# Carrying the last mantissa bit through the two-half-float node table: an added split stage, a restore stage on fetched rows, and a new schedule for both

A Trainium2 kernel in raw Bass, reviewed for correctness before it was run.

## The reference

~~~python
import numpy as np
import jax
import jax.numpy as jnp
def _softmax(x, axis=-1):
    return jax.nn.softmax(x, axis=axis)
def _gelu(x):
    return jax.nn.gelu(x, approximate=True)
def _silu(x):
    return jax.nn.silu(x)
def _sigmoid(x):
    return jax.nn.sigmoid(x)
def _layernorm(x, axis=-1, eps=1e-05):
    m = jnp.mean(x, axis=axis, keepdims=True)
    v = jnp.var(x, axis=axis, keepdims=True)
    return (x - m) / jnp.sqrt(v + eps)
def _scatter_add(tgt, idx, src, axis=0):
    return tgt.at[idx].add(src)
def _segment_sum(src, seg, n):
    return jax.ops.segment_sum(src, seg, n)
kernel_name = 'mk_gnn_preln_d1_gnn_r8_e1dc40'
def setup_inputs(seed: int=0):
    np.random.seed(seed)
    _w = jnp.asarray
    def _rec_inputs():
        import jax
        import jax.numpy as jnp
        _gk = jax.random.key(seed)
        x = -0.000202 + 1 * jax.random.normal(jax.random.fold_in(_gk, 1), (12500, 128), jnp.float32)
        src = jax.random.randint(jax.random.fold_in(_gk, 2), (200000,), 0, 12500, jnp.int32)
        dst = jax.random.randint(jax.random.fold_in(_gk, 3), (200000,), 0, 12500, jnp.int32)
        _o = jnp.argsort(dst, stable=True)
        src = src[_o]
        dst = dst[_o]
        edge_attr_128 = -8.16379e-05 + 0.999858 * jax.random.normal(jax.random.fold_in(_gk, 12), (200000, 128), jnp.float32)
        edge_weight = jax.random.uniform(jax.random.fold_in(_gk, 13), (200000,), jnp.float32, 0.0, 0.999998)
        return (x, src, dst, edge_attr_128, edge_weight)
    x, src, dst, edge_attr_128, edge_weight = _rec_inputs()
    def _L0_gnn_setup():
        import jax, jax.numpy as jnp
        import numpy as np
        N_NODES = 6250
        N_EDGES = 100000
        D = 128
        EPS = 1e-12
        key = jax.random.key(seed)
        ks = jax.random.split(key, 12)
        s = 1.0 / np.sqrt(D)
        return {'node_features': jax.random.normal(ks[0], (N_NODES, D), jnp.float32), 'edge_features': jax.random.normal(ks[1], (N_EDGES, D), jnp.float32), 'src': jax.random.randint(ks[2], (N_EDGES,), 0, N_NODES, jnp.int32), 'dst': jax.random.randint(ks[3], (N_EDGES,), 0, N_NODES, jnp.int32), 'edge_weight_raw': jax.random.uniform(ks[4], (N_EDGES,), jnp.float32), 'W_pool': jax.random.normal(ks[5], (D, D), jnp.float32) * s, 'b_pool': jnp.zeros((D,), jnp.float32), 'W1_self': jax.random.normal(ks[6], (D, D), jnp.float32) * s, 'W1_neigh': jax.random.normal(ks[7], (D, D), jnp.float32) * s, 'b1': jnp.zeros((D,), jnp.float32), 'W2_self': jax.random.normal(ks[8], (D, D), jnp.float32) * s, 'W2_neigh': jax.random.normal(ks[9], (D, D), jnp.float32) * s, 'b2': jnp.zeros((D,), jnp.float32)}
    _L0_gnn_all = _L0_gnn_setup()
    _L0_gnn_in = {k: v for k, v in _L0_gnn_all.items() if k in ('W_pool', 'b_pool', 'W1_self', 'W1_neigh', 'b1', 'W2_self', 'W2_neigh', 'b2')}
    del _L0_gnn_all
    return {'x': x, 'src': src, 'dst': dst, 'edge_attr_128': edge_attr_128, 'edge_weight': edge_weight, 'L0_gnn_W_pool': _L0_gnn_in['W_pool'], 'L0_gnn_b_pool': _L0_gnn_in['b_pool'], 'L0_gnn_W1_self': _L0_gnn_in['W1_self'], 'L0_gnn_W1_neigh': _L0_gnn_in['W1_neigh'], 'L0_gnn_b1': _L0_gnn_in['b1'], 'L0_gnn_W2_self': _L0_gnn_in['W2_self'], 'L0_gnn_W2_neigh': _L0_gnn_in['W2_neigh'], 'L0_gnn_b2': _L0_gnn_in['b2']}
def reference(x, src, dst, edge_attr_128, edge_weight, L0_gnn_W_pool, L0_gnn_b_pool, L0_gnn_W1_self, L0_gnn_W1_neigh, L0_gnn_b1, L0_gnn_W2_self, L0_gnn_W2_neigh, L0_gnn_b2):
    import jax
    import jax.numpy as jnp
    def _L0_gnn_ref(node_features, edge_features, src, dst, edge_weight_raw, W_pool, b_pool, W1_self, W1_neigh, b1, W2_self, W2_neigh, b2):
        import jax, jax.numpy as jnp
        import numpy as np
        N_NODES = 6250
        N_EDGES = 100000
        D = 128
        EPS = 1e-12
        N = node_features.shape[0]
        deg = jax.ops.segment_sum(jnp.ones_like(edge_weight_raw), dst, num_segments=N)
        wsum = jax.ops.segment_sum(edge_weight_raw, dst, num_segments=N)
        w = edge_weight_raw / jnp.maximum(wsum, EPS)[dst]
        feat = jax.nn.relu(node_features @ W_pool + b_pool)
        msg = feat[src] * w[:, None]
        neigh = jax.ops.segment_max(msg, dst, num_segments=N)
        neigh = jnp.where(deg[:, None] > 0, neigh, 0.0)
        rst = node_features @ W1_self + neigh @ W1_neigh + b1
        nrm = jnp.linalg.norm(rst, axis=1, keepdims=True)
        rst = rst / jnp.maximum(nrm, EPS)
        h = jax.nn.relu(rst)
        msg2 = h[src] * w[:, None]
        neigh2 = jax.ops.segment_sum(msg2, dst, num_segments=N) / jnp.maximum(deg, 1.0)[:, None]
        out = jax.nn.relu(h @ W2_self + neigh2 @ W2_neigh + b2)
        return out
    h = jnp.maximum(_layernorm(x, axis=-1), 0.0)
    x = x + _L0_gnn_ref(h, edge_attr_128, src, dst, edge_weight, L0_gnn_W_pool, L0_gnn_b_pool, L0_gnn_W1_self, L0_gnn_W1_neigh, L0_gnn_b1, L0_gnn_W2_self, L0_gnn_W2_neigh, L0_gnn_b2)
    return x
_drawn_inputs = setup_inputs
def setup_inputs(seed=0):
    import zlib
    import numpy as np
    out = dict(_drawn_inputs(seed))
    spreads = {'L0_gnn_b_pool': (0.0, 0.8), 'L0_gnn_b1': (0.0, 0.8), 'L0_gnn_b2': (0.0, 0.1)}
    factors = {'edge_weight': 8.0, 'L0_gnn_W_pool': 8.0, 'L0_gnn_W1_neigh': 8.0, 'L0_gnn_W2_neigh': 8.0}
    for name, (base, spread) in spreads.items():
        noise = np.random.default_rng([zlib.crc32(name.encode()), seed]).standard_normal(out[name].shape)
        drawn = base * np.exp(spread * noise) if base else spread * noise
        out[name] = jnp.asarray(drawn.astype(out[name].dtype))
    for name, factor in factors.items():
        out[name] = (out[name] * factor).astype(out[name].dtype)
    return out
~~~

## The kernel before

This version passed the check below.

Parts that the change does not touch are left out, as marked.

~~~python
from contextlib import ExitStack
import concourse.bass as bass
from concourse import mybir
P = 128
D = 128
N = 12500
E = 200000
NT = 98
NP = NT * P
TS = 1563
EP = TS * P
T = 16
NB = (TS + T - 1) // T
GT = 4
NGR = (NT + GT - 1) // GT
NG = 16
NX = 16
NS = 3
RW = D + 1
NRS = 3
K = 88
LOADS = [1, 1, 2, 4, 5, 6, 6]
NGX = NGR + K // GT
XAT = {128 + 5 * i: i for i in range(K)}
SEQ = [t for t in range(TS) if t not in XAT]
NJ = NT // 2
SPL = 36
SPL1 = 160
Q1 = [(0, 460, 104)] + [(0, 564 + 53 * i, 53) for i in range(18)]
Q2 = [(1, SPL + 46 * i, 46) for i in range(32)]
QUADS = Q1 + Q2
QN = len(QUADS)
K1 = len(Q1) * NJ
NPART = 2
NHOT = (8, 10)
def quad_steps(u):
    phase, t, n = QUADS[u]
    t = (t + n + 25) // 4 * 4
    while t % 16 == 8 or phase == 0 and any(t + i in XAT for i in range(4)):
        t += 4
    return range(t, t + 4)
def through(phase, t):
    return phase * TS + min(t // 4 * 4 + 4, TS)
def ends_group(t):
    return t % 4 == 3 or t == TS - 1
def quad_mul(u):
    return through(QUADS[u][0], quad_steps(u)[-1])
PICKS = {(phase, t + j * n // NJ): [] for phase, t, n in QUADS for j in range(NJ)}
for u, (phase, t, n) in enumerate(QUADS):
    for j in range(NJ):
        PICKS[phase, t + j * n // NJ].append((u, j))
SOURCES = {(phase, max(t // T - 3, 0)): u for u, (phase, t, n) in enumerate(QUADS)}
TAKEN = {(phase, t + n + 7): u for u, (phase, t, n) in enumerate(QUADS)}
READ = {(phase, t + n + 11): u for u, (phase, t, n) in enumerate(QUADS)}
SPLIT = [[(g, k) for r in range(0, NGR, w) for k in range(NPART) for g in range(r, min(r + w, NGR))] for w in (2, 4)]
SPLIT_COUNT = [{gk: 1 + [o for o in order if o[0] % 2 == gk[0] % 2].index(gk) for gk in order} for order in SPLIT]
SPLIT_STEPS = [{n: SPL1 + 4 * n for n in range(NPART * NGR)}, {n: n * 2 // 3 for n in range(NPART * NGR)}]
SPLIT_PLACES = [{t: [n for n in places if places[n] == t] for t in places.values()} for places in SPLIT_STEPS]
assert max(SPLIT_PLACES[1]) < SPL
SCALAR_LAG = 6
PAT = {(QUADS[u][0], t): (u, i) for u in range(QN) for i, t in enumerate(quad_steps(u))}
RL = 16
NGS = 2
RATE = 2.25
STEPS = (SEQ, range(TS))
def row_step(phase, m):
    b = (STEPS[phase][int(P * (m + 1) / RATE)] + 8 + T - 1) // T
    return [t for t in range(T * b + 11, T * b + 7, -1) if phase or t not in XAT][0]
ROWA = [(phase, row_step(phase, m)) for phase in range(2) for m in range((25, 26)[phase])]
NRA = [len([1 for ph, t in ROWA if ph == phase]) for phase in range(2)]
AAT = {pt: m for m, pt in enumerate(ROWA)}
NGP = 2
RLP = 32
PACE = [[28 if phase == 0 and 7 <= b < 37 else 36 for b in range(NB)] for phase in range(2)]
DUE = [[sum(pace[:b]) for b in range(NB + 1)] for pace in PACE]
def sync_step(phase, m):
    b = min(b for b in range(NB + 1) if DUE[phase][b] >= P * (m + 1)) + 1
    return [t for t in range(T * b + 8, T * b + 12) if (phase, t) not in AAT and (phase or t not in XAT)][0]
NRP = [len([b for b in range(NB - 2) if DUE[phase][b] // P < DUE[phase][b + 1] // P]) for phase in range(2)]
ROWS_SP = [(phase, sync_step(phase, m)) for phase in range(2) for m in range(NRP[phase])]
PAIR = {pt: m for m, pt in enumerate(ROWS_SP)}
ORDER = [{t: n for n, t in enumerate(steps)} for steps in STEPS]
assert all(t < TS and pt not in PAT for pt in ROWA + ROWS_SP for t in pt[1:])
FETCHED = set(ROWA) | set(ROWS_SP)
GORD = [(0, t) for t in SEQ if (0, t) not in PAT and (0, t) not in FETCHED] + \
    [(1, t) for t in range(TS) if (1, t) not in PAT and (1, t) not in FETCHED]
SLOT = {pt: n for n, pt in enumerate(GORD)}
AT = {t: n for n, t in enumerate(SEQ)}
H0 = 3
HE = 92
HS = 29
def slot_of(phase, t):
    return SLOT.get((phase, t))
def column(t):
    return XAT[t] if t in XAT else K + AT[t]
LAST = 8
BIG = 2.0 ** 126
NEG = -1.0e38
TINY = 1e-12
LOW = 2.0 ** 12
HIGH = 2.0 ** 14
ALU = mybir.AluOpType
ACT = mybir.ActivationFunctionType
F32 = mybir.dt.float32
BF16 = mybir.dt.bfloat16
F16 = mybir.dt.float16
I32 = mybir.dt.int32
TWO = 0x40000000
U8 = mybir.dt.uint8
def tiles_of(g):
    if g >= NGR:
        return range(NGR * GT + (g - NGR) * GT, NGR * GT + (g - NGR + 1) * GT)
    return range(g * GT, min(g * GT + GT, NT))
def steps_of(b):
    return range(b * T, min(b * T + T, TS))
def hist_of(b):
    early = 2 * (HS - H0)
    if b < HS:
        return [k for k in (2 * (b - H0), 2 * (b - H0) + 1) if k >= 0]
    return [k for k in range(early, NB) if HS + (k - early) * (HE - HS) // (NB - early) == b]
AHEAD = 16
OWN_FIRST, OWN_EACH = 120, 57
OWN = {OWN_FIRST + OWN_EACH * g: g for g in range(NGR + 1)}
assert max(OWN) + AHEAD < TS and OWN_FIRST > SPL + AHEAD
def own_groups(b):
    return [g for g in range(3 * b, 3 * b + 3) if 0 <= g < NGR]
# ... lines 127 to 130 left out
def build(nc, x, src, srcq, srcr, dstx, ew, w_pool, b_pool, w1s, w1n, b1, w2s, w2n, b2, out):
    feat = nc.dram_tensor("feat_tab", (NP, D), F32).ap()
    htab = nc.dram_tensor("h_tab", (NP, D), F32).ap()
    scan1 = nc.dram_tensor("scan1", (EP, RW), F32).ap()
    scan2 = nc.dram_tensor("scan2", (EP, D), F32).ap()
    own1tab = nc.dram_tensor("own1_tab", (NP, D), F32).ap()
    owntab = nc.dram_tensor("own_tab", (NP, D), F32).ap()
    codes = nc.dram_tensor("codes", (QN, 8 * P), BF16).ap()
    with ExitStack() as ctx:
        def sb(name, shape, dt=F32):
            return ctx.enter_context(nc.sbuf_tensor(name, shape, dt))
        def ps(name, shape, dt=F32):
            return ctx.enter_context(nc.psum_tensor(name, shape, dt))
        def sem(name):
            return ctx.enter_context(nc.semaphore(name))
        A = sb("A", [P, NT, D])
        AB = A[:, :, :].rearrange("p n d -> p (n d)").bitcast(F16).rearrange("p (n k d) -> p n k d", k=2, d=D)
        G = sb("G", [P, NG, D])
        GA = sb("GA", [P, NGS, D])
        GP = sb("GP", [P, NGP, D])
        IX = sb("IX", [P, P], I32)
        S = sb("S", [P, NS, T, RW])
        S2 = S[:, :, :, :].rearrange("p n t d -> p n (t d)")[:, :, 0:T * D].rearrange("p n (t d) -> p n t d", d=D)
        SR = (S, S2)
        TMP = S[:, NS - 1, :, :].rearrange("p t d -> p (t d)")[:, 0:TS]
        SRC = sb("SRC", [P, TS], I32)
        nh, nl = T * NT, T * P
        CP = sb("CP", [P, 36 * P])
        CUR = CP[:, 0:TS].bitcast(I32)
        PRV = CP[:, nh:nh + TS].bitcast(I32)
        HI = CP[:, 0:nh].bitcast(BF16).rearrange("p (k n t) -> p k n t", k=4, t=8)
        LO = CP[:, nh:nh + nl].bitcast(BF16).rearrange("p (k n t) -> p k n t", k=4, t=8)
        EW = sb("EW", [P, TS])
        M = sb("M", [P, TS])
        C = sb("C", [P, TS])
        WS = sb("WS", [P, TS])
        HL = sb("HL", [P, TS + 1])
        HB = HL[:, :].bitcast(BF16)[:, 0:TS]
        LB = HL[:, :].bitcast(BF16)[:, TS + 1:2 * TS + 1]
        U = sb("U", [P, K * D])
        XR = U[:, :].rearrange("p (k d) -> p k d", d=D)
        SE = [v[:, 0:8 * P].rearrange("p (k n) -> p k n", k=2) for v in (U, CP)]
        ROWS = [v[:, 8 * P:16 * P].rearrange("p (k n) -> p k n", k=2) for v in (U, CP)]
# ... lines 174 to 182 left out
        NR = part(NRS, GT, RW)
        NTT = part(2, GT, P)
        RST = part(3, GT, D)
        X = part(3, GT, D)
        assert at[0] + (NHOT[1] - 5) * 4 * P <= K * D and (16 + 4 * NHOT[0]) * P <= K * D
        HOT = [[U[:, a:a + 4 * P].bitcast(F16) for a in range(16 * P, (16 + 4 * NHOT[0]) * P, 4 * P)],
# ... lines 189 to 191 left out
        EH = ends[:, 0:4 * P].bitcast(BF16).rearrange("p (k n) -> p k n", k=2)
        EONE = ends[:, 4 * P:6 * P].bitcast(BF16)
        EBIG = ends[:, 6 * P:7 * P].bitcast(BF16).rearrange("p (k n) -> p k n", k=2)
        EPART = ends[:, 7 * P:7 * P + 3 * P // 2].bitcast(BF16).rearrange("p (k n) -> p k n", k=3)
        ECOL = ends[:, 9 * P:13 * P]
        EIOTA = ends[:, 13 * P:17 * P].bitcast(I32)
        ECARRY = ends[:, 13 * P:21 * P].rearrange("p (k n) -> p k n", k=2)
        BB = sb("BB", [P, D])
        nident = sb("nident", [P, P], F16)
        unscale = sb("unscale", [P, 1])
        kcode = sb("kcode", [P, NJ])
        first = S[:, 0, :, :].rearrange("p t d -> p (t d)")
        QX = first[:, 0:8 * P]
        QB = first[:, 8 * P:12 * P].bitcast(BF16)
        second = S[:, 1, :, :].rearrange("p t d -> p (t d)")
        wsq, bsq, wscale = second[:, 4 * P:5 * P], second[:, 5 * P:6 * P], second[:, 6 * P:7 * P]
        F = sb("F", [P, 3, GT, D])
        CX = sb("CX", [P, P + 1])
        W = sb("W", [P, 5, D])
        BO = [sb(f"BO{i}", [P, D]) for i in range(2)]
        ident = sb("ident", [P, P])
        upper = sb("upper", [P, P])
        ones = sb("ones", [P, P])
        nxi = sb("nxi", [P, 2], I32)
        nx = sb("nx", [P, 1])
        CN = sb("CN", [P, NGR])
# ... lines 218 to 321 left out
        s_qp = sem("s_qp")
        s_qc = sem("s_qc")
        s_x2 = [sem(f"s_xx{i}") for i in range(3)]
        s_y = sem("s_y")
        s_si = [sem(f"s_si{i}") for i in range(2)]
        s_o2 = sem("s_o2")
        s_od = sem("s_od")
        s_ac = sem("s_ac")
        s_pq = sem("s_pq")
        s_qi = sem("s_qi")
        s_qe = sem("s_qe")
        s_qs = sem("s_qs")
        s_sp = sem("s_sp")
        s_sd = [sem(f"s_sd{i}") for i in range(2)]
        s_ring = [sem(f"s_ring{i}") for i in range(3)]
        s_os = [sem(f"s_os{i}") for i in range(3)]
        s_ost = [sem(f"s_ost{i}") for i in range(3)]
        def rows(tab, g):
            n = len(tiles_of(g))
            return tab[g * GT * P:(g * GT + n) * P, :].rearrange("(j p) d -> p j d", p=P)
        def uses(slot, n, of):
            return len(range(slot, of, n))
        def all_done(eng, sems, of, times=1):
            for i, s in enumerate(sems):
                eng.wait_ge(s, 16 * uses(i, len(sems), of) * times)
        def arrived(eng, sems, i, of=0, times=1):
            n = len(sems)
            eng.wait_ge(sems[i % n], 16 * (times * uses(i % n, n, of) + i // n + 1))
        iota2 = pC[:, :].bitcast(BF16).rearrange("p (n t) -> p n t", t=8)
        def bank(g):
            return g % 2 if g < NGR else 0
        def part_of(g, k):
            r = tiles_of(g)
            a, c = r[0], r[-1] + 1
            return AB[:, a:c, k, :]
        def split_done(eng, phase, g, k):
            before = phase * NPART * len(range(g % 2, NGR, 2))
            eng.wait_ge(s_sd[g % 2], before + SPLIT_COUNT[phase][g, k])
        def split_bank(phase, g):
            bank = (pR[g % 2], (pR[0], pR[1], pM[0][:, :, :].rearrange("p a b -> p (a b)"), pC)[g % 4])[phase]
            return in_quad(bank, len(tiles_of(g)))
        def scaled(t):
            return (pT, pM)[t // 4 % 2][1][:, t % 4, :]
        def picked(phase):
            return pM[0][:, :, :].rearrange("p a b -> p (a b)"), (pR[0], pC)[phase][:, :]
        def sources(phase):
            return (pR[1], pH)[phase][:, :]
        def raw(g):
            if g >= NGR:
                return XR[:, (g - NGR) * GT:(g - NGR + 1) * GT, :]
            return A[:, g * GT:g * GT + len(tiles_of(g)), :]
        def in_quad(bank, n):
            return bank[:, 0:n * P].rearrange("p (k n) -> p k n", k=n)
        def run_end(g):
            n = len(tiles_of(g))
            return pR[g % 2][:, 0:n * P]
        def turned(g):
            return F[:, g % 3, :, :] if g >= NGR else raw(g)
        def projected(g):
            return raw(g) if g >= NGR else F[:, g % 3, 0:len(tiles_of(g)), :]
        def raw_arrived(eng, g):
            if g >= NGR:
                for i in range((g - NGR) * GT, (g - NGR + 1) * GT):
                    arrived(eng, s_xg, i)
            else:
                eng.wait_ge(s_x[max(i for i in range(len(LOADS)) if sum(LOADS[:i]) <= g)], 16)
        flat = [tab.rearrange("n d -> (n d)").bitcast(U8) for tab in (feat, htab)]
        block = ctx.enter_context(nc.Block())
        @block.sync
        def _(sp):
# ... lines 392 to 449 left out
            def fetch_rows(phase, b):
                for q in range(DUE[phase][b], min(DUE[phase][b + 1], P * NRP[phase])):
                    k, p = phase * NRP[0] + q // P, q % P
                    if p == 0 and k >= NGP:
                        ph, before = ROWS_SP[k - NGP]
                        sp.wait_ge(s_mul, ph * TS + before + 1)
                    if p % RLP == 0:
                        ahead[:] = [sp.alloc_register(f"prow{k}_{p + r}") for r in range(RLP)]
# ... lines 458 to 481 left out
            def store_own1(g):
                sp.wait_ge(s_rc, g + 1)
                if g >= 3:
                    arrived(sp, s_os, g - 3)
                sp.dma_start(rows(own1tab, g), raw(g)).then_inc(s_os[g % 3], 16)
            def load_feat(g):
                arrived(sp, s_os, g)
                if g >= 3:
                    arrived(sp, s_ring, g - 3)
                sp.dma_start(raw(g), rows(feat, g)).then_inc(s_ring[g % 3], 16)
            def load_own1(g):
                if g >= 3:
# ... lines 494 to 522 left out
        def _(pool):
            pool.memset(ident[:, :], 0.0).then_inc(s_cst, 1)
            pool.memset(ones[:, :], 1.0).then_inc(s_cst, 1)
            pool.memset(upper[:, :], 1.0).then_inc(s_cst, 1)
# ... lines 527 to 536 left out
            def edge_phase(phase):
                table = (feat, htab)[phase]
                for t in [t for ph, t in GORD if ph == phase]:
                    n = slot_of(phase, t)
                    if n >= NG:
                        ph, before = GORD[n - NG]
                        pool.wait_ge(s_mul, ph * TS + before + 1)
                    c = column(t)
                    gather(G[:, n % NG, :], table, SRC[:, c:c + 1], s_g[n % NG])
# ... lines 546 to 587 left out
        def _(act):
# ... lines 589 to 605 left out
            for i in range(NGR + 3):
# ... lines 607 to 612 left out
                if i == 13:
                    act.wait_ge(s_m, 1)
                    act.activation(C[:, :], M[:, :], ACT.Identity, scale=-NEG, bias=neg[:, 0:1]).then_inc(s_c, 1)
            ahead = []
            def fetch_row(to, phase, reg, s):
                at = act.snap(reg, donate=True)
                act.dma_start(to.bitcast(U8), flat[phase][bass.ds(at, 4 * D)].rearrange("(a d) -> a d", a=1))\
                    .then_inc(s, 16)
            def fetch_rows(phase, t):
                if t not in ORDER[phase]:
                    return
                n = ORDER[phase][t]
                for q in [q for q in range(int(RATE * n), int(RATE * (n + 1))) if q < P * NRA[phase]]:
                    k, p = phase * NRA[0] + q // P, q % P
                    if p == 0 and k >= NGS:
                        ph, before = ROWA[k - NGS]
                        act.wait_ge(s_mul, ph * TS + before + 1)
                    if p % RL == 0:
                        ahead[:] = [act.alloc_register(f"arow{k}_{p + r}") for r in range(RL)]
                        act.load(ahead, IX[k:k + 1, p:p + RL])
                    fetch_row(GA[p:p + 1, k % NGS, :], phase, ahead[p % RL], s_arow[k % NGS])
            def multiply(phase, t):
                n = slot_of(phase, t)
                fetch_rows(phase, t)
                if (phase, t) in PAT:
                    u, i = PAT[phase, t]
                    act.wait_ge(s_pq, u + 1)
                    v = pT[0][:, i, :]
                elif (phase, t) in AAT:
                    k = AAT[phase, t]
                    act.wait_ge(s_arow[k % NGS], 16 * P * (k // NGS + 1))
                    v = GA[:, k % NGS, :]
                elif (phase, t) in PAIR:
                    k = PAIR[phase, t]
                    act.wait_ge(s_prow[k % NGP], 16 * P * (k // NGP + 1))
                    v = GP[:, k % NGP, :]
                elif n is None:
                    act.wait_ge(s_feat, NGR + XAT[t] // GT + 1)
                    v = XR[:, XAT[t], :]
                else:
                    arrived(act, s_g, n)
                    v = G[:, n % NG, :]
                if t % 4 == 0 and (phase or t >= 8):
                    act.wait_ge(s_cmb, phase * TS + max(t - 4, 0))
                act.activation(scaled(t), v, ACT.Copy, scale=EW[:, t:t + 1]).then_inc(s_mul, 1)
                if (phase, t) in TAKEN:
                    u = TAKEN[phase, t]
                    act.wait_ge(s_od, (u + 1) * NJ)
                    act.wait_ge(s_pq, u)
                    high, low = picked(phase)
                    act.activation(ROWS[phase][:, 0, :], high, ACT.Copy)
                    act.activation(ROWS[phase][:, 1, :], low, ACT.Copy, scale=1.0 / LOW).then_inc(s_ac, 1)
            def split(phase, t):
                for n in SPLIT_PLACES[phase].get(t - SCALAR_LAG, ()):
                    g, k = SPLIT[phase][n]
                    if g % 2 == 0:
                        act.wait_ge(s_sp, phase * NPART * NGR + n + 1)
                        if phase == 0:
                            act.drain()
                        act.activation(part_of(g, k), split_bank(phase, g), ACT.Copy,
                                       scale=(1.0, LOW)[k]).then_inc(s_sd[0], 1)
            act.wait_ge(s_ew, 16)
            act.wait_ge(s_ix, 1)
            act.wait_ge(s_h0, NGR)
            all_done(act, s_fst, NGR)
            for b in range(NB):
                r = steps_of(b)
                for t in r:
                    multiply(0, t)
                    split(0, t)
                if b == 0:
                    act.wait_ge(s_ws, 1)
                if b >= NS:
                    arrived(act, s_sst, b - NS)
                act.activation(S[:, b % NS, 0:len(r), D], WS[:, r[0]:r[-1] + 1], ACT.Copy).then_inc(s_wc, 1)
                if b == 1:
                    act.activation(HB[:, :], PRV, ACT.Copy)
                    act.activation(LB[:, :], CUR, ACT.Copy).then_inc(s_hl, 1)
                if 0 <= b - 1 < NGX - NGR:
                    deviation(NGR + b - 1)
# ... lines 693 to 696 left out
            def carry_rows(phase, g):
                k, n = phase * NGR + g, len(tiles_of(g))
                act.wait_ge(s_fx, k + 1)
                if g >= 2:
                    act.wait_ge(s_nt, k - 1)
                act.activation(ECARRY[:, g % 2, 0:n * P], run_end(g), ACT.Copy).then_inc(s_fc, 1)
            def squares(g):
                r = tiles_of(g)
# ... lines 705 to 727 left out
            for b in range(NB):
                for t in steps_of(b):
                    multiply(1, t)
                    split(1, t)
                    if t in OWN:
                        g = OWN[t]
                        if g < NGR:
                            n = len(tiles_of(g))
                            act.wait_ge(s_qt, g + 1)
                            act.activation(NTT[:, g % 2, 0:n, :], in_quad(pR[0], n), ACT.Copy).then_inc(s_qh, 1)
            for g in range(NGR):
                carry_rows(1, g)
        @block.vector
        def _(dve):
# ... lines 742 to 760 left out
            def turn(g):
# ... lines 762 to 764 left out
                if g >= NGR + 3:
                    dve.wait_ge(s_pm, g - 2)
                dve.tensor_copy(turned(g), pT[bank(g)][:, 0:len(tiles_of(g)), :]).then_inc(s_h0, 1)
            def add_bias(g):
                dve.wait_ge(s_pm, g + 1)
# ... lines 770 to 790 left out
            def scale_others():
# ... lines 792 to 798 left out
                dve.tensor_scalar(W[:, 3:5, :], W[:, 3:5, :], 1.0 / HIGH, None, ALU.mult)
                dve.tensor_scalar(W[:, 2, :], W[:, 2, :], unscale[:, 0:1], None, ALU.mult).then_inc(s_wt, 1)
            scale_pool()
            for i in range(NGR + 3):
# ... lines 803 to 815 left out
                if i == 14:
# ... lines 817 to 821 left out
                    dve.wait_ge(s_ixl, 16)
                    dve.tensor_scalar(IX[:, :], IX[:, :], 9, None, ALU.logical_shift_left).then_inc(s_ix, 1)
            dve.wait_ge(s_ew, 16)
            dve.wait_ge(s_cst, 7)
            dve.wait_ge(s_c, 1)
            dve.wait_ge(s_qs, 16)
            def prelude():
# ... lines 829 to 847 left out
                dve.tensor_scalar(dg[:, 0, :], ident[:, :], ac[:, 0:1], None, ALU.mult)
                dve.tensor_scalar(dg[:, 1, :], ident[:, :], TMP[:, TS - 1:TS], None, ALU.mult).then_inc(s_dg, 1)
                dve.memset(CX[:, 0:1], 0.0)
                dve.tensor_scalar(PRV[:, :], CUR[:, :], 7, None, ALU.logical_shift_right)
# ... lines 852 to 861 left out
            def combine(phase, t):
# ... lines 863 to 871 left out
                if t % 4 == 0:
                    dve.wait_ge(s_mul, phase * TS + min(t + 4, TS))
                if t == 0:
                    dve.tensor_copy(o, g)
# ... lines 876 to 907 left out
            def run_indices():
# ... lines 909 to 913 left out
                link(dve.tensor_tensor(inc[:, :], ef[:, :], pC[:, 256:256 + NT], ALU.add))
                dve.tensor_scalar(eidx[:, :], inc[:, :], 0.0, None, ALU.max).then_inc(s_e, 1)
            def carry(phase):
                w = (abc, cbc)[phase == 0]
# ... lines 918 to 936 left out
            def end_hots(phase, g):
                k, n = phase * NGR + g, len(tiles_of(g))
                if g >= 2:
                    dve.wait_ge(s_fx, k - 1)
                dve.tensor_scalar(EH[:, g % 2, 0:n * P], ECOL[:, 0:n * P], CN[:, g:g + 1], None,
                                  ALU.is_equal).then_inc(s_eh, 1)
            def pick(u, j):
                phase, k = QUADS[u][0], u * NJ + j
                if j == 0:
                    arrived(dve, s_si, u)
                    dve.wait_ge(s_o2, k)
                    link(dve.tensor_copy(sources(phase), SE[phase][:, u % 2, :]))
                if k >= NHOT[phase]:
                    dve.wait_ge(s_od, max(phase * K1, k - NHOT[phase] + 1))
                dve.tensor_scalar(HOT[phase][k % NHOT[phase]], sources(phase).bitcast(BF16), kcode[:, j:j + 1], None,
                                  ALU.is_equal).then_inc(s_o2, 1)
            def split(phase, t):
                for n in SPLIT_PLACES[phase].get(t, ()):
                    g, k = SPLIT[phase][n]
                    if g % 2:
                        if (phase, g, k) == (1, 1, 0):
                            all_done(dve, s_hst, NGR)
                        dve.wait_ge(s_sp, phase * NPART * NGR + n + 1)
                        dve.tensor_scalar(part_of(g, k), split_bank(phase, g), (1.0, LOW)[k], None,
                                          ALU.mult).then_inc(s_sd[1], 1)
            def add_own1(g):
                dve.wait_ge(s_rp, g + 1)
                n = len(tiles_of(g))
                dve.tensor_tensor(raw(g), in_quad(pR[g % 2], n), BO[0][:, :].unsqueeze(1).to_broadcast([P, n, D]),
                                  ALU.add).then_inc(s_rc, 1)
            def keep_own(g):
                dve.wait_ge(s_qp, g + 1)
                if g >= 3:
                    arrived(dve, s_os, g - 3, NGR)
                n = len(tiles_of(g))
                dve.tensor_tensor(F[:, g % 3, 0:n, :], in_quad(pR[1], n),
                                  BO[1][:, :].unsqueeze(1).to_broadcast([P, n, D]), ALU.add).then_inc(s_qc, 1)
            def beside(b, i):
# ... lines 975 to 981 left out
                if (b, i) == (HE + 2, 6):
                    run_indices()
                for n, g in enumerate(own_groups(b)):
                    if i == 4 * n + 2:
                        add_own1(g)
# ... lines 987 to 992 left out
                    turn(NGR + b - 3)
                if i == 14 and 0 <= b - 4 < NGX - NGR:
                    add_bias(NGR + b - 4)
            prelude()
            for b in range(NB):
                for t in steps_of(b):
                    combine(0, t)
                    for u, j in PICKS.get((0, t), ()):
                        pick(u, j)
                    beside(b, t % T)
            carry(0)
            dve.wait_ge(s_od, K1)
            def node_scales(g):
                r = tiles_of(g)
                c = slice(r[0], r[-1] + 1)
                for j in r:
                    arrived(dve, s_n, j)
                link(dve.tensor_scalar(sc2[:, c], NR[:, g % NRS, 0:len(r), D], TINY, None, ALU.max))
                link(dve.reciprocal(sc1[:, c], sc2[:, c]))
                link(dve.tensor_tensor(sc1[:, c], sc1[:, c], has[:, c], ALU.mult))
                dve.tensor_tensor(sc2[:, c], sc1[:, c], rdeg[:, c], ALU.mult).then_inc(s_sc, 1)
            def copy_rows(phase, g):
# ... lines 1015 to 1017 left out
                dve.wait_ge(s_fc, k + 1)
                dve.tensor_tensor(NTT[:, g % 2, 0:n, :], pT[g % 2][:, 0:n, :], in_quad(ECARRY[:, g % 2, :], n),
                                  (ALU.max, ALU.add)[phase]).then_inc(s_nt, 1)
            def own_part(phase, j):
# ... lines 1022 to 1055 left out
            ins.then_inc(s_hend, 1)
            dve.wait_ge(s_b, 96)
            for t in range(TS):
                combine(1, t)
                split(1, t)
                if OWN.get(t, 0) >= 1:
                    keep_own(OWN[t] - 1)
                for u, j in PICKS.get((1, t), ()):
                    pick(u, j)
            carry(1)
            for i in range(NGR + 1):
                if i + 2 < NGR:
                    end_hots(1, i + 2)
                if i < NGR:
                    copy_rows(1, i)
                if i >= 1:
                    g = i - 1
                    n = len(tiles_of(g))
                    link(add_scaled(1, g, pM[g % 2]))
# ... lines 1075 to 1081 left out
        def _(pe):
            def project(o, lhs, w):
                return pe.matmul(o, lhs, W[:, w, :], start=True, stop=True)
            def turn(g):
                pe.wait_ge(s_norm, g + 1)
                if g >= 2:
                    pe.wait_ge(s_h0, g - 1 if g < NGR else g)
                for j in tiles_of(g):
                    ins = pe.transpose(pT[bank(g)][:, j % GT, :], raw(g)[:, j % GT, :], ident[:, :])
                ins.then_inc(s_tp, 1)
            def pool_features(g):
                pe.wait_ge(s_h0, g + 1)
                if g >= 2:
                    pe.wait_ge(s_add, g - 1 if g < NGR else g)
                for j in tiles_of(g):
                    ins = project(pM[bank(g)][:, j % GT, :], turned(g)[:, j % GT, :], 0)
                ins.then_inc(s_pm, 1)
            pe.wait_ge(s_cst, 7)
            pe.wait_ge(s_wq, 1)
            pe.matmul(pC[:, 0:P], ones[:, :], wsq, start=True, stop=True).then_inc(s_wn, 1)
            pe.wait_ge(s_wt, 1)
            pe.transpose(pC[:, P:2 * P], wscale, ident[:, :]).then_inc(s_wr, 1)
            for i in range(NGR + 1):
                if i < NGR:
# ... lines 1106 to 1109 left out
            def histogram(k):
                pe.wait_ge(s_oh, k + 1)
                r = steps_of(k)
                for i, t in enumerate(r):
                    v = 2 * (k % 2) + i // 8
                    ins = pe.matmul(pH[:, 0:NT], LO[:, v, :, i % 8], HI[:, v, :, i % 8],
                                    start=(t == 0), stop=(t == TS - 1))
                ins.then_inc(s_hist, 1)
            def read_picked(u):
# ... lines 1119 to 1121 left out
                for i in range(4):
                    c = slice(i * P, (i + 1) * P)
                    pe.matmul(pT[0][:, i, :], ROWS[QUADS[u][0]][:, 0, c], ident[:, :], start=True, stop=False)
                    ins = pe.matmul(pT[0][:, i, :], ROWS[QUADS[u][0]][:, 1, c], ident[:, :], start=False, stop=True)
                ins.then_inc(s_pq, 1)
            def picks(phase, t):
                for u, j in PICKS.get((phase, t), ()):
                    k = u * NJ + j
                    if k == 0:
                        pe.wait_ge(s_add, NGX)
                        split_done(pe, 0, NGR - 1, NPART - 1)
                        split_done(pe, 0, NGR - 2, NPART - 1)
                    if j == 0 and u >= 1:
                        pe.wait_ge(s_ac, u)
                    pe.wait_ge(s_o2, k + 1)
                    for i in range(2):
                        hot = HOT[phase][k % NHOT[phase]][:, 4 * P * i:4 * P * (i + 1)]
                        v = 2 * j + i
                        for n, o in enumerate(picked(phase)):
                            ins = pe.matmul(o, AB[:, v, n, :], hot, start=(v == 0), stop=(v == NT - 1))
                    ins.then_inc(s_od, 1)
                if (phase, t) in READ:
                    read_picked(READ[phase, t])
            def project_own1(g):
                if g >= 2:
                    pe.wait_ge(s_rc, g - 1)
                n = len(tiles_of(g))
                for i, j in enumerate(tiles_of(g)):
                    ins = project(in_quad(pR[g % 2], n)[:, i, :], A[:, j, :], 1)
                ins.then_inc(s_rp, 1)
            def split(phase, n):
                g, k = SPLIT[phase][n]
                o = split_bank(phase, g)
                if k:
                    split_done(pe, phase, g, k - 1)
                    pe.matmul(o, nident[:, :], part_of(g, k - 1), start=False, stop=True,
                              skip_group_check=True).then_inc(s_sp, 1)
                else:
                    if phase == 0:
                        pe.wait_ge(s_rc, NGR)
                        arrived(pe, s_ring, g)
                    w = (2, 4)[phase]
                    if g >= w:
                        split_done(pe, phase, g - w, NPART - 1)
                    pe.matmul(o, ident[:, :], raw(g), start=True, stop=True).then_inc(s_sp, 1)
            pe.wait_ge(s_dg, 1)
            pe.matmul(pC[:, 0:P], ones[:, :], dg[:, 0, :], start=True, stop=True)
            pe.matmul(pC[:, P:2 * P], ones[:, :], dg[:, 1, :], start=True, stop=True).then_inc(s_bc, 1)
            for b in range(NB):
                if 0 <= b - 3 < NGX - NGR:
                    turn(NGR + b - 3)
                if 0 <= b - 4 < NGX - NGR:
                    pool_features(NGR + b - 4)
                for g in own_groups(b):
                    project_own1(g)
                for t in steps_of(b):
# ... lines 1178 to 1183 left out
                    if t == T * (HE + 2):
                        pe.wait_ge(s_hc, 1)
                        pe.matmul(pC[:, 256:256 + NT], upper[:, :], deg[:, :], start=True, stop=True)
                        pe.matmul(pC[:, 0:NT], ones[:, :], deg[:, :], start=True,
                                  stop=True).then_inc(s_cum, 1)
            def carry(phase):
                pe.wait_ge(s_cmb, (phase + 1) * TS)
                last = TS - 1
                pe.transpose(pC[:, 0:P], SR[phase][:, last // T % NS, last % T, 0:D], ident[:, :]).then_inc(s_lt, 1)
                pe.wait_ge(s_cx, phase + 1)
                pe.transpose(pC[:, P:2 * P], CX[:, 0:P], ident[:, :]).then_inc(s_cp, 1)
            def run_carries(phase, g):
                k, n = phase * NGR + g, len(tiles_of(g))
# ... lines 1197 to 1234 left out
            def turn_own(g):
# ... lines 1236 to 1239 left out
                for i in range(n):
                    ins = pe.transpose(in_quad(pR[0], n)[:, i, :], RST[:, g % 3, i, :], ident[:, :])
                ins.then_inc(s_qt, 1)
            def project_own(g):
                pe.wait_ge(s_qh, g + 1)
                if g >= 1:
                    pe.wait_ge(s_qc, g)
                n = len(tiles_of(g))
                for i in range(n):
                    ins = project(in_quad(pR[1], n)[:, i, :], NTT[:, g % 2, i, :], 3)
                ins.then_inc(s_qp, 1)
            for n in range(NPART * NGR):
                split(1, n)
            split_done(pe, 1, NGR - 1, NPART - 1)
            split_done(pe, 1, NGR - 2, NPART - 1)
            for t in range(TS):
                picks(1, t)
                if t + AHEAD in OWN:
                    g = OWN[t + AHEAD]
                    if g < NGR:
                        turn_own(g)
                    if g >= 1:
                        project_own(g - 1)
            carry(1)
            node_stage(1, s_y)
_NAMES = ["x", "src", "srcq", "srcr", "dstx", "ew", "w_pool", "b_pool", "w1s", "w1n", "b1", "w2s", "w2n", "b2"]
def kernel(x, src, dst, edge_attr_128, edge_weight, L0_gnn_W_pool, L0_gnn_b_pool, L0_gnn_W1_self,
# ... lines 1267 to 1269 left out
    from concourse.bass_utils import run_bass_kernel_spmd
    def filled(a, before, n, value):
        a = np.asarray(a)
        o = np.full((n,) + a.shape[1:], value, a.dtype)
        o[before:before + a.shape[0]] = a
        return o
    dstx = filled(dst, 1, EP + 1 + TS, N)
    dstx[0] = -1
    order = sorted(range(TS), key=column)
    srcs = filled(src, 0, EP, 0).reshape(P, TS)
    srcq = np.stack([srcs[:, list(quad_steps(u))].T.reshape(-1) for u in range(QN)])
# ... lines 1281 to 1286 left out
    for name, a in zip(_NAMES, given):
        a = np.ascontiguousarray(np.asarray(a))
        arrays[f"in_{name}"] = a
        args.append(nc.dram_tensor(f"in_{name}", a.shape, mybir.dt.from_np(a.dtype), kind="ExternalInput").ap())
    out = nc.dram_tensor("out_0", (NP, D), F32, kind="ExternalOutput").ap()
# ... lines 1292 to 1295 left out
~~~

## The change

The node table in `A` is kept as two fp16 parts so that the PE can pick rows with one-hot matmuls, but two 11-bit parts cannot always hold a 24-bit significand. Table values come out of a relu, so their sign bit is free. The new first stage moves the lowest mantissa bit into the sign before the split, and after a pick ACT takes `Abs` while DVE ORs the sign back in as the last bit. Split work is redistributed between DVE and ACT, and the pick windows move to make room for the longer chains.

~~~diff
--- before.py
+++ after.py
@@ -23,20 +23,20 @@
 NGX = NGR + K // GT
 XAT = {128 + 5 * i: i for i in range(K)}
 SEQ = [t for t in range(TS) if t not in XAT]
 NJ = NT // 2
-SPL = 36
+SPL = 65
 SPL1 = 160
-Q1 = [(0, 460, 104)] + [(0, 564 + 53 * i, 53) for i in range(18)]
-Q2 = [(1, SPL + 46 * i, 46) for i in range(32)]
+Q1 = [(0, 460, 104)] + [(0, 564 + 56 * i, 56) for i in range(17)]
+Q2 = [(1, SPL + 47 * i, 47) for i in range(31)]
 QUADS = Q1 + Q2
 QN = len(QUADS)
 K1 = len(Q1) * NJ
-NPART = 2
+NWORK = 3
 NHOT = (8, 10)
 def quad_steps(u):
     phase, t, n = QUADS[u]
-    t = (t + n + 25) // 4 * 4
+    t = (t + n + 37) // 4 * 4
     while t % 16 == 8 or phase == 0 and any(t + i in XAT for i in range(4)):
         t += 4
     return range(t, t + 4)
 def through(phase, t):
@@ -51,11 +51,17 @@
         PICKS[phase, t + j * n // NJ].append((u, j))
 SOURCES = {(phase, max(t // T - 3, 0)): u for u, (phase, t, n) in enumerate(QUADS)}
 TAKEN = {(phase, t + n + 7): u for u, (phase, t, n) in enumerate(QUADS)}
 READ = {(phase, t + n + 11): u for u, (phase, t, n) in enumerate(QUADS)}
-SPLIT = [[(g, k) for r in range(0, NGR, w) for k in range(NPART) for g in range(r, min(r + w, NGR))] for w in (2, 4)]
-SPLIT_COUNT = [{gk: 1 + [o for o in order if o[0] % 2 == gk[0] % 2].index(gk) for gk in order} for order in SPLIT]
-SPLIT_STEPS = [{n: SPL1 + 4 * n for n in range(NPART * NGR)}, {n: n * 2 // 3 for n in range(NPART * NGR)}]
+LASTBIT = {(phase, t + n + 25): u for u, (phase, t, n) in enumerate(QUADS)}
+UNSIGN = {(phase, t + n + 25): u for u, (phase, t, n) in enumerate(QUADS)}
+SPLIT = [[(g, k) for r in range(0, NGR, w) for k in range(NWORK) for g in range(r, min(r + w, NGR))] for w in (2, 4)]
+def by_vector(g, k):
+    return k == 0 or g % 3 > 0
+SPLIT_COUNT = [{gk: 1 + [o for o in order if by_vector(*o) == by_vector(*gk)].index(gk) for gk in order}
+               for order in SPLIT]
+SPLIT_DONE = [len([o for o in SPLIT[0] if by_vector(*o) == v]) for v in (False, True)]
+SPLIT_STEPS = [{n: SPL1 + 4 * n for n in range(NWORK * NGR)}, {n: n * 7 // 8 for n in range(NWORK * NGR)}]
 SPLIT_PLACES = [{t: [n for n in places if places[n] == t] for t in places.values()} for places in SPLIT_STEPS]
 assert max(SPLIT_PLACES[1]) < SPL
 SCALAR_LAG = 6
 PAT = {(QUADS[u][0], t): (u, i) for u in range(QN) for i, t in enumerate(quad_steps(u))}
@@ -106,8 +112,9 @@
 F16 = mybir.dt.float16
 I32 = mybir.dt.int32
 TWO = 0x40000000
 U8 = mybir.dt.uint8
+U32 = mybir.dt.uint32
 def tiles_of(g):
     if g >= NGR:
         return range(NGR * GT + (g - NGR) * GT, NGR * GT + (g - NGR + 1) * GT)
     return range(g * GT, min(g * GT + GT, NT))
@@ -198,8 +205,9 @@
         ECARRY = ends[:, 13 * P:21 * P].rearrange("p (k n) -> p k n", k=2)
         BB = sb("BB", [P, D])
         nident = sb("nident", [P, P], F16)
         unscale = sb("unscale", [P, 1])
+        odd = sb("odd", [P, GT * D], U32)[:, :]
         kcode = sb("kcode", [P, NJ])
         first = S[:, 0, :, :].rearrange("p t d -> p (t d)")
         QX = first[:, 0:8 * P]
         QB = first[:, 8 * P:12 * P].bitcast(BF16)
@@ -327,8 +335,10 @@
         s_o2 = sem("s_o2")
         s_od = sem("s_od")
         s_ac = sem("s_ac")
         s_pq = sem("s_pq")
+        s_lb = sem("s_lb")
+        s_us = sem("s_us")
         s_qi = sem("s_qi")
         s_qe = sem("s_qe")
         s_qs = sem("s_qs")
         s_sp = sem("s_sp")
@@ -354,10 +364,10 @@
             r = tiles_of(g)
             a, c = r[0], r[-1] + 1
             return AB[:, a:c, k, :]
         def split_done(eng, phase, g, k):
-            before = phase * NPART * len(range(g % 2, NGR, 2))
-            eng.wait_ge(s_sd[g % 2], before + SPLIT_COUNT[phase][g, k])
+            v = by_vector(g, k)
+            eng.wait_ge(s_sd[v], phase * SPLIT_DONE[v] + SPLIT_COUNT[phase][g, k])
         def split_bank(phase, g):
             bank = (pR[g % 2], (pR[0], pR[1], pM[0][:, :, :].rearrange("p a b -> p (a b)"), pC)[g % 4])[phase]
             return in_quad(bank, len(tiles_of(g)))
         def scaled(t):
@@ -635,9 +645,9 @@
                 n = slot_of(phase, t)
                 fetch_rows(phase, t)
                 if (phase, t) in PAT:
                     u, i = PAT[phase, t]
-                    act.wait_ge(s_pq, u + 1)
+                    act.wait_ge(s_lb, u + 1)
                     v = pT[0][:, i, :]
                 elif (phase, t) in AAT:
                     k = AAT[phase, t]
                     act.wait_ge(s_arow[k % NGS], 16 * P * (k // NGS + 1))
@@ -654,8 +664,13 @@
                     v = G[:, n % NG, :]
                 if t % 4 == 0 and (phase or t >= 8):
                     act.wait_ge(s_cmb, phase * TS + max(t - 4, 0))
                 act.activation(scaled(t), v, ACT.Copy, scale=EW[:, t:t + 1]).then_inc(s_mul, 1)
+                if (phase, t) in UNSIGN:
+                    u = UNSIGN[phase, t]
+                    act.wait_ge(s_pq, u + 1)
+                    act.activation(odd.bitcast(F32), pT[0][:, :, :].rearrange("p a b -> p (a b)"),
+                                   ACT.Abs).then_inc(s_us, 1)
                 if (phase, t) in TAKEN:
                     u = TAKEN[phase, t]
                     act.wait_ge(s_od, (u + 1) * NJ)
                     act.wait_ge(s_pq, u)
@@ -664,14 +679,14 @@
                     act.activation(ROWS[phase][:, 1, :], low, ACT.Copy, scale=1.0 / LOW).then_inc(s_ac, 1)
             def split(phase, t):
                 for n in SPLIT_PLACES[phase].get(t - SCALAR_LAG, ()):
                     g, k = SPLIT[phase][n]
-                    if g % 2 == 0:
-                        act.wait_ge(s_sp, phase * NPART * NGR + n + 1)
+                    if not by_vector(g, k):
+                        act.wait_ge(s_sp, phase * NWORK * NGR + n + 1)
                         if phase == 0:
                             act.drain()
-                        act.activation(part_of(g, k), split_bank(phase, g), ACT.Copy,
-                                       scale=(1.0, LOW)[k]).then_inc(s_sd[0], 1)
+                        act.activation(part_of(g, k - 1), split_bank(phase, g), ACT.Copy,
+                                       scale=(1.0, LOW)[k - 1]).then_inc(s_sd[0], 1)
             act.wait_ge(s_ew, 16)
             act.wait_ge(s_ix, 1)
             act.wait_ge(s_h0, NGR)
             all_done(act, s_fst, NGR)
@@ -952,14 +967,26 @@
                                   ALU.is_equal).then_inc(s_o2, 1)
             def split(phase, t):
                 for n in SPLIT_PLACES[phase].get(t, ()):
                     g, k = SPLIT[phase][n]
-                    if g % 2:
-                        if (phase, g, k) == (1, 1, 0):
+                    if by_vector(g, k):
+                        if (phase, g, k) == (1, 0, 0):
                             all_done(dve, s_hst, NGR)
-                        dve.wait_ge(s_sp, phase * NPART * NGR + n + 1)
-                        dve.tensor_scalar(part_of(g, k), split_bank(phase, g), (1.0, LOW)[k], None,
-                                          ALU.mult).then_inc(s_sd[1], 1)
+                        dve.wait_ge(s_sp, phase * NWORK * NGR + n + 1)
+                        if k:
+                            dve.tensor_scalar(part_of(g, k - 1), split_bank(phase, g), (1.0, LOW)[k - 1], None,
+                                              ALU.mult).then_inc(s_sd[1], 1)
+                        else:
+                            bits, flags = split_bank(phase, g).bitcast(U32), in_quad(odd, len(tiles_of(g)))
+                            link(dve.tensor_scalar(flags, bits, 31, None, ALU.logical_shift_left))
+                            dve.scalar_tensor_tensor(out=raw(g).bitcast(U32), in0=bits, scalar=0xFFFFFFFE, in1=flags,
+                                                     op0=ALU.bitwise_and, op1=ALU.bitwise_or).then_inc(s_sd[1], 1)
+            def last_bits(phase, t):
+                if (phase, t) in LASTBIT:
+                    dve.wait_ge(s_us, LASTBIT[phase, t] + 1)
+                    bits = pT[0][:, :, :].rearrange("p a b -> p (a b)").bitcast(U32)
+                    dve.scalar_tensor_tensor(out=bits, in0=bits, scalar=31, in1=odd, op0=ALU.logical_shift_right,
+                                             op1=ALU.bitwise_or).then_inc(s_lb, 1)
             def add_own1(g):
                 dve.wait_ge(s_rp, g + 1)
                 n = len(tiles_of(g))
                 dve.tensor_tensor(raw(g), in_quad(pR[g % 2], n), BO[0][:, :].unsqueeze(1).to_broadcast([P, n, D]),
@@ -998,8 +1025,9 @@
                 for t in steps_of(b):
                     combine(0, t)
                     for u, j in PICKS.get((0, t), ()):
                         pick(u, j)
+                    last_bits(0, t)
                     beside(b, t % T)
             carry(0)
             dve.wait_ge(s_od, K1)
             def node_scales(g):
@@ -1061,8 +1089,9 @@
                 if OWN.get(t, 0) >= 1:
                     keep_own(OWN[t] - 1)
                 for u, j in PICKS.get((1, t), ()):
                     pick(u, j)
+                last_bits(1, t)
             carry(1)
             for i in range(NGR + 1):
                 if i + 2 < NGR:
                     end_hots(1, i + 2)
@@ -1128,10 +1157,10 @@
                 for u, j in PICKS.get((phase, t), ()):
                     k = u * NJ + j
                     if k == 0:
                         pe.wait_ge(s_add, NGX)
-                        split_done(pe, 0, NGR - 1, NPART - 1)
-                        split_done(pe, 0, NGR - 2, NPART - 1)
+                        split_done(pe, 0, NGR - 1, 2)
+                        split_done(pe, 0, NGR - 2, 2)
                     if j == 0 and u >= 1:
                         pe.wait_ge(s_ac, u)
                     pe.wait_ge(s_o2, k + 1)
                     for i in range(2):
@@ -1151,19 +1180,22 @@
                 ins.then_inc(s_rp, 1)
             def split(phase, n):
                 g, k = SPLIT[phase][n]
                 o = split_bank(phase, g)
-                if k:
-                    split_done(pe, phase, g, k - 1)
-                    pe.matmul(o, nident[:, :], part_of(g, k - 1), start=False, stop=True,
+                if k == 2:
+                    split_done(pe, phase, g, 1)
+                    pe.matmul(o, nident[:, :], part_of(g, 0), start=False, stop=True,
                               skip_group_check=True).then_inc(s_sp, 1)
+                elif k == 1:
+                    split_done(pe, phase, g, 0)
+                    pe.matmul(o, ident[:, :], raw(g), start=True, stop=True).then_inc(s_sp, 1)
                 else:
                     if phase == 0:
                         pe.wait_ge(s_rc, NGR)
                         arrived(pe, s_ring, g)
                     w = (2, 4)[phase]
                     if g >= w:
-                        split_done(pe, phase, g - w, NPART - 1)
+                        split_done(pe, phase, g - w, 2)
                     pe.matmul(o, ident[:, :], raw(g), start=True, stop=True).then_inc(s_sp, 1)
             pe.wait_ge(s_dg, 1)
             pe.matmul(pC[:, 0:P], ones[:, :], dg[:, 0, :], start=True, stop=True)
             pe.matmul(pC[:, P:2 * P], ones[:, :], dg[:, 1, :], start=True, stop=True).then_inc(s_bc, 1)
@@ -1247,12 +1279,12 @@
                 n = len(tiles_of(g))
                 for i in range(n):
                     ins = project(in_quad(pR[1], n)[:, i, :], NTT[:, g % 2, i, :], 3)
                 ins.then_inc(s_qp, 1)
-            for n in range(NPART * NGR):
+            for n in range(NWORK * NGR):
                 split(1, n)
-            split_done(pe, 1, NGR - 1, NPART - 1)
-            split_done(pe, 1, NGR - 2, NPART - 1)
+            split_done(pe, 1, NGR - 1, 2)
+            split_done(pe, 1, NGR - 2, 2)
             for t in range(TS):
                 picks(1, t)
                 if t + AHEAD in OWN:
                     g = OWN[t + AHEAD]
~~~

## The check

The check is the build for the chip, then a run in the instruction-level simulator with its race detector on. The run must end, and the outputs must be finite and agree with the reference within bounds. The ways it can end:

A. it passes
B. a data race: two accesses to the same memory (SBUF, PSUM or DRAM) that nothing orders, a PSUM bank conflict among them
C. a semaphore race: a wait that different increments can meet, or an increment or clear that is not ordered with a wait and can change what the wait sees
D. deadlock or hang: instructions wait on each other for ever, whether the build finds the cycle, the simulator stops, or the run times out
E. NaN or inf turns up in an output or on the way
F. wrong values: finite, but they differ from the reference by more than the check allows
G. a read of memory that was never written or still holds another tile's data, or an access out of bounds
H. the build refuses the kernel: no space, an operand or instruction that the hardware rules do not allow, or a check of the builder such as low-precision accumulation
I. the chip stops the program with an error

## The review, before the run

**Split chain, data.** Stage 0 copies `raw(g)` into a PSUM bank. DVE forms `flags`, then rewrites `raw(g)`.
- Stage 1 waits `split_done(pe, phase, g, 0)` and reloads the bank with `start=True`.
- Stage 2 waits for part 0 and subtracts it.
- Bank reuse waits `split_done(pe, phase, g - w, 2)`.
- The shift into `odd` is wrapped in `link`. The Trainium skill's "VectorE: DVE Perf Modes" says same-engine read-after-write needs such a wait.
- In phase 1 the first DVE write of `raw(0)` follows `all_done(dve, s_hst, NGR)`. In phase 0 the PE has waited `s_ring`, and DVE waits `s_sp`. Safe.

**Counts.** There are 25 groups and 75 items. ACT owns k=1,2 for the nine groups with g%3==0, so 18 items; DVE owns 57. `SPLIT_DONE` is [18, 57] and holds for both phases. Before the picks, waiting on (24,2) demands all 18 ACT items. (23,2) demands 56 DVE items, and the 57th, (24,0), was already awaited by PE stage 1. Safe.

**Deadlock, phase 0.**
- PE item n needs item n-2, except in the tail, where it needs n-1.
- DVE at step p may need an ACT item run at p-2. `combine(p)` has already required ACT's multiplies through p+3.
- Tail: DVE 448, PE 452, ACT 458, PE 456, ACT 462. ACT at 462 needs only `s_cmb` >= 456.
- Picks begin at 460, and DVE first needs a finished pick at 476.

**Deadlock, phase 1.**
- PE item n needs n-4 (n-1 in the tail), and places are n*7//8.
- DVE at p therefore needs ACT at p+2 or p+3. That asks for `s_cmb` of at most floor4(p+3)-4, which DVE has already given.
- The last place is 64 < `SPL` = 65, and ACT finishes at 70. DVE first blocks on a pick near 74. Safe.

**Restore chain.** Let e be the end of a pick window.
- `TAKEN` is e+7, `READ` e+11, and both `UNSIGN` and `LASTBIT` e+25. `PAT` starts between e+34 and e+41.
- `s_pq` orders PE before ACT, `s_us` ACT before DVE, and `s_lb` DVE before the multiply.
- The next window's `READ` comes at e+58 at the earliest, after the last `PAT` step at e+44. The quads reach 1555 and 1559, inside 1563.
- `PAT` avoids t%16==8, so it misses the fetched rows at 8..11.

**`odd` shared by flags and Abs.** Phase 0 flags end at 448. ACT's first Abs is at 589, behind `s_pq`, which is behind the split waits. ACT waits `s_lb` before the next Abs. In phase 1, `n*7//8` places (0,0) and (1,0) at the same step, so a DVE write of `odd` follows a DVE read with no semaphore between. That is write-after-read on an in-order engine, with the earlier write already linked. It is the weakest ordering here, but it should not be a race.

**PSUM overlap.** `sources(0)` is `pR[1]`, written by DVE at 460. The last split in that bank is (23,2), read by DVE itself at 444. `pR[0]` is released by the (24,2) wait. Each new DVE instruction has only one PSUM input, which the skill's "PSUM — Partial Sum Buffer" allows. PSUM writes are 4-byte.

**Numerics.** With the last bit cleared, the remainder after an fp16 part is at most 2^11 units, so both parts are exact in the normal range. Sign and last bit survive `ROWS` and the fp32 sum. Zero keeps bit 0. For values below fp16's normal range the error stays tiny. This rests on the tables being non-negative, as the reference's relu gives; the store itself lies in lines left out.

**Least trusted.** `scalar=0xFFFFFFFE` in `scalar_tensor_tensor` does not fit fp32 or int32. It is right only if the immediate is carried as raw uint32 bits. The skill's "DVE: scalar operands, raw-bit mode, write accounting and state across instructions" says raw-bit immediates are 32-bit patterns, and both ops in each instruction are bit operations on U32. Next is SBUF room: `odd` adds 2 KiB per partition to roughly 195 KiB of visible tensors, plus allocations not shown, against about 208 KiB.

Chances: A 74, B 6, C 1, D 4, E 1, F 5, G 1, H 7, I 1.

Forecast: A

## The result

The version failed with a data race.

~~~text
RaceCondition: Single-core race (core 0)
WRITE(odd) without proper synchronization with prior op READ(odd) which is DVE instruction #3911, but this WRITE is only synchronized with DVE instructions through #3910.
Prior Instruction I-43559 : DVE TensorScalarPtr out=[dt.uint32@A_set:[[12544, 128], [1, 512]]] in=[dt.uint32@pR0_set:[[512, 128], [1, 512]], 4294967294, dt.uint32@odd_set:[[512, 128], [1, 512]]] op0=AluOpType.bitwise_and reverse0=False op1=AluOpType.bitwise_or reverse1=False apply_transpose=False is_tensor_scalar_addr=False is_scalar_tensor_tensor=True is_tensor_tensor_scan=False negate_second_output=False  update:S[s_sd1]++1
Current Instruction I-43561 : DVE TensorScalarPtr wait:S[s_sp]>=77 out=[dt.uint32@odd_set:[[512, 128], [1, 512]]] in=[dt.uint32@pR1_set:[[512, 128], [1, 512]], 31] op0=AluOpType.logical_shift_left reverse0=False op1=AluOpType.bypass reverse1=False apply_transpose=False is_tensor_scalar_addr=False is_scalar_tensor_tensor=False is_tensor_tensor_scan=False negate_second_output=False 
~~~

## The repair

A later version passed the same check. Against the failing version:

~~~diff
--- before.py
+++ after.py
@@ -971,18 +971,19 @@
                     if by_vector(g, k):
                         if (phase, g, k) == (1, 0, 0):
                             all_done(dve, s_hst, NGR)
                         dve.wait_ge(s_sp, phase * NWORK * NGR + n + 1)
                         if k:
                             dve.tensor_scalar(part_of(g, k - 1), split_bank(phase, g), (1.0, LOW)[k - 1], None,
                                               ALU.mult).then_inc(s_sd[1], 1)
                         else:
                             bits, flags = split_bank(phase, g).bitcast(U32), in_quad(odd, len(tiles_of(g)))
+                            dve.drain()
                             link(dve.tensor_scalar(flags, bits, 31, None, ALU.logical_shift_left))
                             dve.scalar_tensor_tensor(out=raw(g).bitcast(U32), in0=bits, scalar=0xFFFFFFFE, in1=flags,
                                                      op0=ALU.bitwise_and, op1=ALU.bitwise_or).then_inc(s_sd[1], 1)
             def last_bits(phase, t):
                 if (phase, t) in LASTBIT:
                     dve.wait_ge(s_us, LASTBIT[phase, t] + 1)
                     bits = pT[0][:, :, :].rearrange("p a b -> p (a b)").bitcast(U32)
                     dve.scalar_tensor_tensor(out=bits, in0=bits, scalar=31, in1=odd, op0=ALU.logical_shift_right,
                                              op1=ALU.bitwise_or).then_inc(s_lb, 1)
~~~

## Why

**The fault.** Both bit operations of the new stage 0 use one scratch tensor, `odd`, through the view `flags`. Each stage-0 item on DVE is two instructions:

- `link(dve.tensor_scalar(flags, bits, 31, None, ALU.logical_shift_left))` writes `odd`.
- `dve.scalar_tensor_tensor(... in1=flags ...).then_inc(s_sd[1], 1)` reads `odd` and writes `raw(g)`.

`link` wraps only the first. It orders the write of the flags before their read. The second instruction signals `s_sd[1]`, which PE waits on. DVE does not wait on it before writing `odd` for the next group. So where two stage-0 items follow each other directly, the read by one and the write by the next have only program order between them.

**The trip.** The current instruction carries `wait:S[s_sp]>=77`. The code waits for `phase * NWORK * NGR + n + 1`. With `NWORK` 3 and `NGR` 25, 77 is phase 1, n = 1. `SPLIT[1]` has width 4 and starts (0,0), (1,0), so n = 1 is group 1, k = 0. Its bank is `pR[1]`, which matches `pR1_set`. The prior instruction reads `pR0_set` and `odd_set`, and writes `A_set` with 4294967294 as its scalar. It is the second instruction of (0,0).

The phase-1 places are `n * 7 // 8`, which gives 0 for both n = 0 and n = 1. Both items therefore run in one call of `split(1, 0)`, with no `combine` between them. The only wait between them is on `s_sp`. PE raises that count for item 1 without waiting for (0,0) on DVE, because both groups are below `w` = 4 and skip `split_done`. DVE #3910 fits the linked flags write and #3911 the read of `odd`. The message says the new write is synchronized through #3910 but not #3911, which is what `link` on the first instruction alone would leave.

**How wide it is.** Equal places fall at n = 8m and 8m+1. Among stage-0 items this gives (0,1), (24,25) and (48,49): groups 0 and 1, 8 and 9, 16 and 17. The run reports the first. The other two have the same shape by counting and were not shown to fail.

Phase 0 places items four steps apart and was not reported. Other DVE work runs between those items, but `combine` and `beside` are partly left out. Which wait covers phase 0 is not settled, nor whether phase-1 items one step apart would have been reported.

**The repair.** The whole diff is one line, `dve.drain()`, placed before the linked flags write. The Trainium skill's "PSUM — Partial Sum Buffer" says a drain waits for the engine to go fully idle. The earlier `scalar_tensor_tensor` has then finished reading `odd` before the next write begins. This is real ordering, not a silenced check. It runs in every stage-0 item, so it covers all three pairs and the items at neighbouring steps. The later version that carries it passed the same check.

The bit arithmetic, the counts of `s_sp` and `s_sd`, the `Abs` chain and the new schedule are unchanged by the repair, and the version with the drain passed with them as they are. The equal places of the phase-1 schedule are part of the trip, but they needed no change once the read was ordered before the next write.

## On a chip

Harm on a chip is not shown. The Trainium skill's "VectorE: DVE Perf Modes" measures stale data for a same-engine read-after-write without a semaphore, but gives no measurement of a write following a read; here both instructions walk `odd` in the same order on one queue, so a wrong result looks unlikely, which is inference. If the write did overtake the read, the overtaken elements of group 0 would take group 1's last bits as their signs.

## The review in hindsight

The review reached the exact place and dismissed it: "That is write-after-read on an in-order engine, with the earlier write already linked. It is the weakest ordering here, but it should not be a race." It had worked out that `n*7//8` puts (0,0) and (1,0) at one step with "no semaphore between", and still gave B only 6.

The unchecked assumption was that program order on DVE settles a write after a read. The same review had just treated program order as insufficient for read-after-write, and no page it cited exempts the reverse case. Ending B is a race between accesses "that nothing orders", and the check runs with the race detector on.

The printed code had the rest: `link` closes only over the `tensor_scalar`, the reading instruction signals only `s_sd[1]`, and `split` on DVE has no wait on that semaphore before it writes `odd` again. The link on "the earlier write" did not order the later read before the next write. The review then named the `0xFFFFFFFE` immediate as least trusted; the later version passed with that immediate unchanged.

## What to carry to other kernels

When a change adds a single-buffered scratch tensor that one engine both writes and reads, check two orderings: the write before its read, and that read before the next trip's write. A link on the producer covers only the first. Here the race detector reported a missing second ordering although both instructions sat on one engine's queue. Evaluate the schedule formula with real numbers, since an integer division that puts two items at one step removes the other instructions that might have held a wait between them.
